# Spectral convolution, causal attention and top-two mixture-of-experts block

A Trainium2 kernel in raw Bass, and a series of changes to it. Each change is traced through the code, then its result is given.

The kernel keeps all 4096 tokens in SBUF as `x`, with a channel-major copy `xc`, and runs the five engines as separate programs ordered only by counting semaphores. A first phase builds the time embedding, the mixing weights and their norm, applies group normalisation to `xc`, and computes the truncated spectrum `spec`. A software-pipelined loop over 16 batches then adds the inverse transform, does layer normalisation, causal attention and router logits, with each of the eight PSUM banks handed between the tensor engine and its readers by a pair of semaphores, or two pairs for `psT2`. The vector engine picks the top two experts per token, and the scalar engine supplies the exponential. A last loop over 8 experts and 8 tiles of 512 tokens runs up-projection, Gelu into `h` and down-projection, and the vector engine adds each weighted result into `x` before one DMA stores it.

## The inputs

The reference program's inputs, by name, type and shape:

~~~text
x: float32 [16, 16, 16, 256]
L0_conv_t: float32 [16]
L0_conv_weights1: float32 [16, 16, 16, 2]
L0_conv_ke_weights: float32 [4, 8, 32]
L0_conv_ke_bias: float32 [1, 1, 32]
L1_attn_W_q: float32 [256, 256]
L1_attn_W_k: float32 [256, 256]
L1_attn_W_v: float32 [256, 256]
L1_attn_W_o: float32 [256, 256]
L1_ffn_router_w: float32 [256, 8]
L1_ffn_w_fc: float32 [8, 256, 1024]
L1_ffn_w_proj: float32 [8, 1024, 256]
~~~

## The kernel

This version passes the check below.

~~~python
from contextlib import ExitStack
import numpy as np
import concourse.bass as bass
from concourse import mybir
F32 = mybir.dt.float32
ALU = mybir.AluOpType
ACT = mybir.ActivationFunctionType
AX_X = mybir.AxisListType.X
P = 128
B, HT, WI, D = 16, 16, 16, 256
TOK = B * HT * WI
SEQ = HT * WI
NT = TOK // P
DH = D // P
MODES = 16
MC = 2 * MODES
NG = WI * MC // P
HEADS, MIDCH = 4, 32
GN_EPS, LN_EPS = 1e-5, 1e-5
E, DFF = 8, 1024
FC = DFF // P
TT = 512
NTT = TOK // TT
MASKED = -1e30
MAGIC = 1.5 * 2.0 ** 23
TWO_PI = 2.0 * np.pi
PI_LOW = 3.1415925
def two_pi_parts():
    parts, rest = [], TWO_PI
    for _ in range(3):
        step = 2.0 ** (np.floor(np.log2(rest)) - 8)
        parts.append(float(np.floor(rest / step) * step))
        rest -= parts[-1]
    return parts + [float(np.float32(rest))]
def constants():
    l = np.arange(D)
    x = np.arange(MODES)
    angle = 2 * np.pi * np.outer(l, x) / D
    dft = np.stack([np.cos(angle), -np.sin(angle)], axis=-1).reshape(D, MC)
    weight = np.where(x == 0, 1.0, 2.0)[:, None] / D
    idft = np.stack([np.cos(angle.T) * weight, -np.sin(angle.T) * weight], axis=1).reshape(MC, D)
    same_mode = np.repeat(np.repeat(np.eye(MODES), 2, 0), 2, 1)
    c, c2 = np.arange(MC)[:, None] % 2, np.arange(MC)[None, :] % 2
    sign_r = np.where((c == 1) & (c2 == 0), -1.0, 1.0)
    sign_i = np.where((c == 0) & (c2 == 1), 1.0, -1.0)
    masks = np.stack([same_mode * sign_r, same_mode * sign_i, same_mode * (c == 0)], axis=1)
    masks = np.tile(masks, (4, 1, 1))
    q, k = np.arange(P)[:, None], np.arange(P)[None, :]
    causal = np.concatenate([np.zeros((P, P)), np.where(k <= q, 0.0, MASKED)], axis=1)
    half = MIDCH // 2
    steps = -np.float32(np.log(10000.0)) * np.arange(half, dtype=np.float32) / np.float32(half)
    freqs = np.exp(steps.astype(np.float64)).astype(np.float32)
    angles = np.stack([np.tile(freqs, 2), np.repeat([1.0, 0.0], half), np.repeat([0.0, 1.0], half)], axis=1)
    f = np.float32
    return {
        "c_dft": dft.astype(f), "c_idft": idft.astype(f), "c_masks": masks.astype(f),
        "c_causal": causal.astype(f), "c_ident": np.eye(P, dtype=f),
        "c_group": np.kron(np.eye(P // 8), np.full((8, 8), 1 / 8)).astype(f),
        "c_angles": angles.astype(f),
    }
def hybrid_block(nc, x_tok_d, x_ch_d, t_d, mixr_w_d, mixi_w_d, temb_rw_d, temb_iw_d, bias_d, wq_d, wk_d, wv_d, wo_t_d,
                 router_d, w_fc_d, w_proj_d, c_dft_d, c_idft_d, c_masks_d, c_causal_d, c_ident_d, c_group_d,
                 c_angles_d, out_d):
    with ExitStack() as ctx:
        def sb(name, shape, dt=F32):
            return ctx.enter_context(nc.sbuf_tensor(name, shape, dt))
        def ps(name):
            return ctx.enter_context(nc.psum_tensor(name, [P, 512], F32))
        def sem(name):
            return ctx.enter_context(nc.semaphore(name))
        x = sb("x", [P, NT, D])
        xc = sb("xc", [P, DH, TOK])
        ident = sb("ident", [P, P])
        causal = sb("causal", [P, SEQ])
        dft = sb("dft", [P, DH, MC])
        idft = sb("idft", [MC, D])
        masks = sb("masks", [P, 3, MC])
        group = sb("group", [P, P])
        angles = sb("angles", [MIDCH, 3])
        wq, wk, wv, wo_t = (sb(n, [P, DH, D]) for n in ("wq", "wk", "wv", "wo_t"))
        router = sb("router", [P, DH, E])
        mixr_w = sb("mixr_w", [P, NG, WI, 2])
        mixi_w = sb("mixi_w", [P, NG, WI, 2])
        mix_r = sb("mix_r", [P, NG, WI, MODES, 2])
        mix_i = sb("mix_i", [P, NG, WI, MODES, 2])
        mix_abs = sb("mix_abs", [P, NG, WI, MODES, 2])
        sq = sb("sq", [P, NG * WI, 2])
        wabs = sb("wabs", [P, NG * WI])
        temb_rw = sb("temb_rw", [MIDCH, P])
        temb_iw = sb("temb_iw", [MIDCH, P])
        bias = sb("bias", [P, 2])
        t_row = sb("t_row", [MIDCH, HT])
        ang = sb("ang", [MIDCH, 4, HT])
        emb = sb("emb", [MIDCH, HT])
        temb = sb("temb", [P, 2, HT])
        tsq = sb("tsq", [P, 2, HT])
        tabs = sb("tabs", [P, HT])
        inv = sb("inv", [P, NG * HT])
        gst = sb("gst", [P, 8, 6])
        gmv = sb("gmv", [P, 8, 2])
        ggm = sb("ggm", [P, 8, 2])
        gtmp = sb("gtmp", [P, 3, 8])
        zr = sb("zr", [P, NG, B, HT])
        zi = sb("zi", [P, NG, B, HT])
        spec = sb("spec", [MC, TOK])
        qk_w = sb("qk_w", [P, DH, D])
        vo_w = sb("vo_w", [P, DH, D])
        spec_b = sb("spec_b", [MC, SEQ])
        st1, st2 = sb("st1", [P, 2, 6]), sb("st2", [P, 2, 6])
        mv1, mv2 = sb("mv1", [P, 2, 2]), sb("mv2", [P, 2, 2])
        rs1, rs2 = sb("rs1", [P, 2]), sb("rs2", [P, 2])
        xn = sb("xn", [P, 2, D])
        xn2 = sb("xn2", [P, 2, D])
        xn_t = sb("xn_t", [P, DH, SEQ])
        xn2_t = sb("xn2_t", [P, DH, SEQ])
        g_t = sb("g_t", [P, DH, SEQ])
        v_b = sb("v_b", [P, 2, D])
        s_b = sb("s_b", [P, 3 * P])
        p_b = sb("p_b", [P, 3 * P])
        p_t = sb("p_t", [P, 3 * P])
        nmax = sb("nmax", [P, 2])
        rsum = sb("rsum", [P, 2])
        rinv = sb("rinv", [P, 2])
        logits = sb("logits", [P, NT, E])
        hot = sb("hot", [P, 4, NT, E])
        top = sb("top", [P, 4, NT])
        combine = sb("combine", [P, NT, E])
        fc = sb("fc", [P, DH, DFF])
        proj = sb("proj", [P, FC, D])
        h = sb("h", [P, FC, TT])
        psT1, psT2, psG, psV, psS, psP, psO, psI = banks = [ps(n) for n in (
            "psT1", "psT2", "psG", "psV", "psS", "psP", "psO", "psI")]
        ld_emb, ld_x, ld_qkvo, ld_gn, ld_conv, ld_attn = (
            sem(n) for n in ("ld_emb", "ld_x", "ld_qkvo", "ld_gn", "ld_conv", "ld_attn"))
        ld_xc = [sem(f"ld_xc{c}") for c in range(4)]
        emb_step, emb_ready, sin_ready, temb_mm, temb_step, temb_ready = (
            sem(n) for n in ("emb_step", "emb_ready", "sin_ready", "temb_mm", "temb_step", "temb_ready"))
        mix_built, wabs_step, wabs_ready, norm_mm, inv_step, inv_ready = (
            sem(n) for n in ("mix_built", "wabs_step", "wabs_ready", "norm_mm", "inv_step", "inv_ready"))
        qkvo_mm, qkvo_ready = sem("qkvo_mm"), sem("qkvo_ready")
        gn_step, gn_stats, gn_mm, gn_done = (sem(n) for n in ("gn_step", "gn_stats", "gn_mm", "gn_done"))
        dft_mm, z_ready, mix_mm, spec_ready = (sem(n) for n in ("dft_mm", "z_ready", "mix_mm", "spec_ready"))
        spec_copied, idft_mm, x1_ready, ln1_step, xn_ready = (
            sem(n) for n in ("spec_copied", "idft_mm", "x1_ready", "ln1_step", "xn_ready"))
        t1_mm, xnt_ready, g_mm, gt_ready, v_mm, v_ready, s_mm = (
            sem(n) for n in ("t1_mm", "xnt_ready", "g_mm", "gt_ready", "v_mm", "v_ready", "s_mm"))
        s_masked, nmax_ready, probs_ready, pt_mm, pt_ready, pv_mm, rinv_ready = (
            sem(n) for n in ("s_masked", "nmax_ready", "probs_ready", "pt_mm", "pt_ready", "pv_mm", "rinv_ready"))
        x2_ready, ln2_step, xn2_ready, t2_mm, xn2t_ready, r_mm, logits_ready, xn2t_kept = (
            sem(n) for n in ("x2_ready", "ln2_step", "xn2_ready", "t2_mm", "xn2t_ready", "r_mm", "logits_ready", "xn2t_kept"))
        csel_ready, top_exp = sem("csel_ready"), sem("top_exp")
        idle = sb("idle", [P, 1])
        power, power_ready = sb("power", [P, 2, NG * WI]), sem("power_ready")
        gn_rs, rs1_ready, rs2_ready = sem("gn_rs"), sem("rs1_ready"), sem("rs2_ready")
        csel = sb("csel", [P, 4])
        rank = sb("rank", [P, NT, E])
        top_step, ld_w, up_mm, h_ready, down_mm, added, out_done = (
            sem(n) for n in ("top_step", "ld_w", "up_mm", "h_ready", "down_mm", "added", "out_done"))
        block = ctx.enter_context(nc.Block())
        @block.sync
        def _(sp):
            sp.dma_start(t_row[:, :], t_d.rearrange("(a t) -> a t", a=1).broadcast_to([MIDCH, HT])).then_inc(ld_emb, 16)
            sp.dma_start(angles[:, :], c_angles_d).then_inc(ld_emb, 16)
            sp.dma_start(temb_rw[:, :], temb_rw_d).then_inc(ld_emb, 16)
            sp.dma_start(temb_iw[:, :], temb_iw_d).then_inc(ld_emb, 16)
            sp.dma_start(bias[:, :], bias_d).then_inc(ld_emb, 16)
            sp.dma_start(group[:, :], c_group_d).then_inc(ld_gn, 16)
            for c in range(4):
                n = TOK // 4
                sp.dma_start(xc[:, :, c * n:(c + 1) * n],
                             x_ch_d.rearrange("(h p) n -> p h n", p=P)[:, :, c * n:(c + 1) * n]).then_inc(ld_xc[c], 16)
            sp.dma_start(x[:, :, :], x_tok_d.rearrange("(n p) d -> p n d", p=P)).then_inc(ld_x, 16)
            with sp.Fori(0, E) as e:
                sp.wait_ge(down_mm, e * (4 * NTT))
                sp.dma_start(fc[:, :, :], w_fc_d[bass.ds(e, 1)].rearrange("a (h p) f -> p (a h) f", p=P)).then_inc(ld_w, 16)
                sp.dma_start(proj[:, :, :], w_proj_d[bass.ds(e, 1)].rearrange("a (c p) d -> p (a c) d", p=P)).then_inc(ld_w, 16)
            sp.wait_ge(added, E * NTT * 4)
            sp.dma_start(out_d.rearrange("(n p) d -> p n d", p=P), x[:, :, :]).then_inc(out_done, 16)
            sp.wait_ge(out_done, 16)
        @block.gpsimd
        def _(pool):
            nc.gpsimd.memset(power[:, 0, :], 0.5).then_inc(power_ready, 1)
            nc.gpsimd.memset(power[:, 1, :], -0.5).then_inc(power_ready, 1)
            pool.wait_ge(power_ready, 2)
            pool.wait_ge(ld_conv, 16 * 4)
            for src, dst, m in ((mixr_w, mix_r, 0), (mixi_w, mix_i, 1)):
                for g in range(NG):
                    nc.gpsimd.tensor_tensor(
                        dst[:, g], src[:, g].unsqueeze(2).broadcast_to([P, WI, MODES, 2]),
                        masks[:, m].rearrange("p (a x c) -> p a x c", a=1, c=2).broadcast_to([P, WI, MODES, 2]),
                        ALU.mult).then_inc(mix_built, 1)
            pool.wait_ge(wabs_step, 2)
            nc.gpsimd.tensor_tensor(wabs[:, :], wabs[:, :], power[:, 0, :], ALU.pow).then_inc(wabs_ready, 1)
            pool.wait_ge(wabs_ready, 1)
            for g in range(NG):
                nc.gpsimd.tensor_tensor(
                    mix_abs[:, g], wabs[:, g * WI:(g + 1) * WI].rearrange("p (o x c) -> p o x c", x=1, c=1).broadcast_to([P, WI, MODES, 2]),
                    masks[:, 2].rearrange("p (a x c) -> p a x c", a=1, c=2).broadcast_to([P, WI, MODES, 2]),
                    ALU.mult).then_inc(mix_built, 1)
            pool.wait_ge(temb_step, 4)
            nc.gpsimd.tensor_tensor(tabs[:, :], tabs[:, :], power[:, 0, 0:HT], ALU.pow).then_inc(temb_ready, 1)
            with pool.Fori(0, 4) as c:
                pool.wait_ge(gn_step, c * 7 + 7)
                nc.gpsimd.tensor_tensor(gtmp[:, 2, :], gtmp[:, 2, :], power[:, 1, 0:8], ALU.pow).then_inc(gn_rs, 1)
            def rsqrt(b, rs, step, ready):
                pool.wait_ge(step, b * 5 + 5)
                nc.gpsimd.tensor_tensor(rs[:, :], rs[:, :], power[:, 1, 0:2], ALU.pow).then_inc(ready, 1)
            def copy_spec(b):
                pool.wait_ge(idft_mm, b)
                nc.gpsimd.tensor_copy(spec_b[:, :], spec[:, bass.ds(b * SEQ, SEQ)]).then_inc(spec_copied, 1)
            ln1, ln2 = (rs1, ln1_step, rs1_ready), (rs2, ln2_step, rs2_ready)
            pool.wait_ge(spec_ready, WI)
            nc.gpsimd.tensor_copy(spec_b[:, :], spec[:, 0:SEQ]).then_inc(spec_copied, 1)
            copy_spec(1)
            rsqrt(0, *ln1)
            copy_spec(2)
            rsqrt(1, *ln1)
            with pool.Fori(2, B - 1) as k:
                copy_spec(k + 1)
                rsqrt(k, *ln1)
                rsqrt(k - 2, *ln2)
            rsqrt(B - 1, *ln1)
            rsqrt(B - 3, *ln2)
            rsqrt(B - 2, *ln2)
            rsqrt(B - 1, *ln2)
        @block.scalar
        def _(act):
            act.dma_start(mixr_w[:, :, :, :], mixr_w_d).then_inc(ld_conv, 16)
            act.dma_start(mixi_w[:, :, :, :], mixi_w_d).then_inc(ld_conv, 16)
            act.dma_start(masks[:, :, :], c_masks_d).then_inc(ld_conv, 16)
            act.dma_start(dft[:, :, :], c_dft_d.rearrange("(h p) m -> p h m", p=P)).then_inc(ld_conv, 16)
            for dst, src in ((wq, wq_d), (wk, wk_d), (wv, wv_d), (wo_t, wo_t_d)):
                act.dma_start(dst[:, :, :], src.rearrange("(h p) d -> p h d", p=P)).then_inc(ld_qkvo, 16)
            act.dma_start(ident[:, :], c_ident_d).then_inc(ld_attn, 16)
            act.dma_start(idft[:, :], c_idft_d).then_inc(ld_attn, 16)
            act.dma_start(causal[:, :], c_causal_d).then_inc(ld_attn, 16)
            act.dma_start(router[:, :, :], router_d.rearrange("(h p) e -> p h e", p=P)).then_inc(ld_attn, 16)
            act.wait_ge(emb_ready, 1)
            nc.scalar.activation(emb[:, :], ang[:, 0, :], ACT.Sin).then_inc(sin_ready, 1)
            for w, bank in ((qk_w, psG), (vo_w, psV)):
                act.wait_ge(qkvo_mm, 1 if w is qk_w else 2)
                nc.scalar.activation(w[:, :, :], bank[:, :], ACT.Copy).then_inc(qkvo_ready, 1)
            def front(b):
                act.wait_ge(t1_mm, b + 1)
                if not isinstance(b, int) or b > 0:
                    act.wait_ge(s_mm, b)
                nc.scalar.activation(xn_t[:, :, :], psT1[:, :], ACT.Copy).then_inc(xnt_ready, 1)
                act.wait_ge(g_mm, b + 1)
                nc.scalar.activation(g_t[:, :, :], psG[:, :], ACT.Copy, scale=float(D) ** -0.5).then_inc(gt_ready, 1)
            def values(b):
                act.wait_ge(v_mm, b + 1)
                if not isinstance(b, int) or b > 0:
                    act.wait_ge(pv_mm, b)
                nc.scalar.activation(v_b[:, :, :], psV[:, :], ACT.Copy).then_inc(v_ready, 1)
            def softmax(b):
                act.wait_ge(nmax_ready, b + 1)
                if not isinstance(b, int) or b > 0:
                    act.wait_ge(pt_mm, b)
                    act.wait_ge(rinv_ready, b)
                nc.scalar.activation(p_b[:, 0:P], s_b[:, 0:P], ACT.Exp, bias=nmax[:, 0:1],
                                     accum_out=rsum[:, 0:1]).then_inc(probs_ready, 1)
                nc.scalar.activation(p_b[:, P:3 * P], s_b[:, P:3 * P], ACT.Exp, bias=nmax[:, 1:2],
                                     accum_out=rsum[:, 1:2]).then_inc(probs_ready, 1)
            front(0)
            values(0)
            softmax(0)
            with act.Fori(1, B) as b:
                front(b)
                values(b)
                softmax(b)
            act.wait_ge(top_step, 13)
            nc.scalar.activation(top[:, 3, :], top[:, 2, :], ACT.Exp).then_inc(top_exp, 1)
            with act.Fori(0, E * NTT) as n:
                for f in range(FC):
                    act.wait_ge(up_mm, n * FC + f + 1)
                    if f == 0:
                        act.wait_ge(down_mm, n * 4)
                    nc.scalar.activation(h[:, f, :], banks[f % 4][:, :], ACT.Gelu).then_inc(h_ready, 1)
        @block.vector
        def _(dve):
            steps = [0]
            def link(ins):
                steps[0] += 1
                ins.then_inc(emb_step, 1)
                dve.wait_ge(emb_step, steps[0])
            v = nc.vector
            def alone(s, value):
                dve.wait_ge(s, value)
                v.memset(idle[:, :], 0.0)
            dve.wait_ge(ld_emb, 16 * 5)
            a, turns, near = ang[:, 0, :], ang[:, 1, :], ang[:, 2, :]
            link(v.tensor_scalar(a, t_row[:, :], angles[:, 0:1], None, ALU.mult))
            link(v.tensor_scalar(turns, a, 1 / TWO_PI, MAGIC, ALU.mult, ALU.add))
            link(v.tensor_scalar(turns, turns, MAGIC, None, ALU.subtract))
            for part in two_pi_parts():
                link(v.scalar_tensor_tensor(a, turns, -part, a, ALU.mult, ALU.add))
            link(v.tensor_scalar(a, a, PI_LOW, -PI_LOW, ALU.min, ALU.max))
            link(v.scalar_tensor_tensor(near, a, -1.0, a, ALU.mult, ALU.min))
            link(v.tensor_scalar(near, near, np.pi / 2, angles[:, 2:3], ALU.add, ALU.mult))
            v.scalar_tensor_tensor(a, a, angles[:, 1:2], near, ALU.mult, ALU.add).then_inc(emb_ready, 1)
            dve.wait_ge(ld_conv, 16 * 4)
            flat = mixr_w[:, :, :, :].rearrange("p g o c -> p (g o) c")
            v.tensor_tensor(sq[:, :, :], flat, flat, ALU.mult).then_inc(wabs_step, 1)
            dve.wait_ge(wabs_step, 1)
            v.tensor_tensor(wabs[:, :], sq[:, :, 0], sq[:, :, 1], ALU.add).then_inc(wabs_step, 1)
            dve.wait_ge(temb_mm, 1)
            for c in range(2):
                v.tensor_scalar(temb[:, c, :], psT1[:, c * HT:(c + 1) * HT], bias[:, c:c + 1], None,
                                ALU.add).then_inc(temb_step, 1)
            dve.wait_ge(temb_step, 2)
            v.tensor_tensor(tsq[:, :, :], temb[:, :, :], temb[:, :, :], ALU.mult).then_inc(temb_step, 1)
            dve.wait_ge(temb_step, 3)
            v.tensor_tensor(tabs[:, :], tsq[:, 0, :], tsq[:, 1, :], ALU.add).then_inc(temb_step, 1)
            dve.wait_ge(norm_mm, 1)
            v.tensor_scalar(inv[:, :], psI[:, 0:NG * HT], 1e-12, 1.0, ALU.add, ALU.max).then_inc(inv_step, 1)
            dve.wait_ge(inv_step, 1)
            v.reciprocal(inv[:, :], inv[:, :]).then_inc(inv_ready, 1)
            PER = 7
            for c in range(4):
                dve.wait_ge(ld_xc[c], 16)
                tiles = [(b, hh) for b in range(4) for hh in range(DH)]
                for j, (b, hh) in enumerate(tiles):
                    ins = v.bn_stats(gst[:, j, :], xc[:, hh, c * 1024 + b * SEQ:c * 1024 + (b + 1) * SEQ])
                ins.then_inc(gn_step, 1)
                dve.wait_ge(gn_step, c * PER + 1)
                for j in range(8):
                    ins = v.bn_aggr(gmv[:, j, :], gst[:, j, :])
                ins.then_inc(gn_step, 1)
                dve.wait_ge(gn_step, c * PER + 2)
                mean, var = gmv[:, :, 0], gmv[:, :, 1]
                v.tensor_tensor(gtmp[:, 0, :], mean, mean, ALU.mult).then_inc(gn_step, 1)
                dve.wait_ge(gn_step, c * PER + 3)
                v.tensor_tensor(var, var, gtmp[:, 0, :], ALU.add).then_inc(gn_stats, 1)
                dve.wait_ge(gn_mm, c + 1)
                v.tensor_copy(ggm[:, :, :], psT2[:, 0:16]).then_inc(gn_step, 1)
                dve.wait_ge(gn_step, c * PER + 4)
                v.tensor_tensor(gtmp[:, 1, :], ggm[:, :, 0], ggm[:, :, 0], ALU.mult).then_inc(gn_step, 1)
                dve.wait_ge(gn_step, c * PER + 5)
                v.tensor_tensor(gtmp[:, 2, :], ggm[:, :, 1], gtmp[:, 1, :], ALU.subtract).then_inc(gn_step, 1)
                dve.wait_ge(gn_step, c * PER + 6)
                v.tensor_scalar(gtmp[:, 2, :], gtmp[:, 2, :], GN_EPS, None, ALU.add).then_inc(gn_step, 1)
                dve.wait_ge(gn_rs, c + 1)
                for j, (b, hh) in enumerate(tiles):
                    at = xc[:, hh, c * 1024 + b * SEQ:c * 1024 + (b + 1) * SEQ]
                    v.tensor_scalar(at, at, ggm[:, j, 0:1], gtmp[:, 2, j:j + 1], ALU.subtract,
                                    ALU.mult).then_inc(gn_done, 1)
            dve.wait_ge(temb_ready, 1)
            for g in range(NG):
                dve.wait_ge(dft_mm, g + 1)
                for z, c in ((zr, 0), (zi, 1)):
                    v.tensor_tensor(z[:, g, :, :], banks[g][:, 0:B * HT],
                                    temb[:, c:c + 1, :].broadcast_to([P, B, HT]), ALU.mult).then_inc(z_ready, 1)
            dve.wait_ge(inv_ready, 1)
            for o in range(WI):
                og, j = o // 4, o % 4
                if j == 0:
                    dve.wait_ge(mix_mm, og + 1)
                rows = slice(32 * j, 32 * j + 32)
                v.tensor_tensor(spec[:, :].rearrange("p (b t o) -> p b t o", b=B, o=WI)[:, :, :, o],
                                banks[4 + og][rows, 0:B * HT],
                                inv[rows, og * HT:(og + 1) * HT].unsqueeze(1).broadcast_to([32, B, HT]),
                                ALU.mult).then_inc(spec_ready, 1)
            def norm(b, rows, st, mv, rs, outs, step, rs_ready, ready, read, first):
                for s in range(2):
                    v.bn_stats(st[:, s, :], rows[:, s, :]).then_inc(step, 1)
                alone(step, b * 5 + 2)
                for s in range(2):
                    v.bn_aggr(mv[:, s, :], st[:, s, :]).then_inc(step, 1)
                dve.wait_ge(step, b * 5 + 4)
                v.tensor_scalar(rs[:, :], mv[:, :, 1], LN_EPS, None, ALU.add).then_inc(step, 1)
                dve.wait_ge(rs_ready, b + 1)
                if not first:
                    dve.wait_ge(read, b)
                for s in range(2):
                    v.tensor_scalar(outs[:, s, :], rows[:, s, :], mv[:, s, 0:1], rs[:, s:s + 1],
                                    ALU.subtract, ALU.mult).then_inc(ready, 1)
            def tiles_of(b):
                return x[:, bass.ds(b * 2, 2), :]
            def conv_out(b, first=False):
                dve.wait_ge(idft_mm, b + 1)
                v.tensor_tensor(tiles_of(b), psI[:, :], tiles_of(b), ALU.add).then_inc(x1_ready, 1)
                alone(x1_ready, b + 1)
                norm(b, tiles_of(b), st1, mv1, rs1, xn, ln1_step, rs1_ready, xn_ready, t1_mm, first)
            def mask_and_max(b, first=False):
                dve.wait_ge(s_mm, b + 1)
                if not first:
                    dve.wait_ge(probs_ready, b * 2)
                v.tensor_tensor(s_b[:, 0:P], psS[:, 0:P], causal[:, P:2 * P], ALU.add).then_inc(s_masked, 1)
                v.tensor_tensor(s_b[:, P:3 * P], psS[:, P:3 * P], causal[:, :], ALU.add).then_inc(s_masked, 1)
                dve.wait_ge(s_masked, b * 2 + 2)
                v.tensor_reduce(nmax[:, 0:1], s_b[:, 0:P], AX_X, ALU.max, negate=True)
                v.tensor_reduce(nmax[:, 1:2], s_b[:, P:3 * P], AX_X, ALU.max, negate=True).then_inc(nmax_ready, 1)
            def probs_out(b):
                dve.wait_ge(pt_mm, b + 1)
                v.tensor_copy(p_t[:, :], psP[:, 0:3 * P]).then_inc(pt_ready, 1)
                dve.wait_ge(probs_ready, b * 2 + 2)
                v.reciprocal(rinv[:, :], rsum[:, :]).then_inc(rinv_ready, 1)
            def attn_out(b, first=False):
                dve.wait_ge(pv_mm, b + 1)
                dve.wait_ge(rinv_ready, b + 1)
                rows = tiles_of(b)
                for s in range(2):
                    v.scalar_tensor_tensor(rows[:, s, :], psO[:, s * D:(s + 1) * D], rinv[:, s:s + 1], rows[:, s, :],
                                           ALU.mult, ALU.add).then_inc(x2_ready, 1)
                alone(x2_ready, b * 2 + 2)
                norm(b, rows, st2, mv2, rs2, xn2, ln2_step, rs2_ready, xn2_ready, t2_mm, first)
            def router_in(b, first=False):
                dve.wait_ge(t2_mm, b + 1)
                if not first:
                    dve.wait_ge(r_mm, b)
                v.tensor_copy(xn2_t[:, :, :], psT2[:, :]).then_inc(xn2t_ready, 1)
                dve.wait_ge(xn2t_ready, b + 1)
                v.tensor_copy(xc[:, :, bass.ds(b * SEQ, SEQ)], xn2_t[:, :, :]).then_inc(xn2t_kept, 1)
            def logits_out(b):
                dve.wait_ge(r_mm, b + 1)
                v.tensor_copy(logits[:, bass.ds(b * 2, 2), :], psT2[:, 0:2 * E]).then_inc(logits_ready, 1)
            dve.wait_ge(ld_x, 16)
            dve.wait_ge(ld_attn, 16 * 4)
            conv_out(0, True)
            conv_out(1)
            mask_and_max(0, True)
            probs_out(0)
            conv_out(2)
            attn_out(0, True)
            mask_and_max(1)
            router_in(0, True)
            logits_out(0)
            probs_out(1)
            conv_out(3)
            attn_out(1)
            mask_and_max(2)
            with dve.Fori(3, B - 1) as k:
                router_in(k - 2)
                logits_out(k - 2)
                probs_out(k - 1)
                conv_out(k + 1)
                attn_out(k - 1)
                mask_and_max(k)
            router_in(B - 3)
            logits_out(B - 3)
            probs_out(B - 2)
            attn_out(B - 2)
            mask_and_max(B - 1)
            router_in(B - 2)
            logits_out(B - 2)
            probs_out(B - 1)
            attn_out(B - 1)
            router_in(B - 1)
            logits_out(B - 1)
            stp = [0]
            def then(ins):
                stp[0] += 1
                ins.then_inc(top_step, 1)
                dve.wait_ge(top_step, stp[0])
            dve.wait_ge(logits_ready, B)
            for e in range(E):
                ins = v.memset(rank[:, :, e], float(E - e))
            then(ins)
            def wide(a):
                return a.unsqueeze(2).broadcast_to([P, NT, E])
            l1 = logits[:, :, :]
            for n in range(2):
                best, key, one, cand = top[:, n, :], top[:, 2, :], hot[:, n], hot[:, 2]
                then(v.tensor_reduce(best, l1, AX_X, ALU.max))
                then(v.tensor_tensor(cand, l1, wide(best), ALU.is_equal))
                then(v.tensor_tensor(cand, cand, rank[:, :, :], ALU.mult))
                then(v.tensor_reduce(key, cand, AX_X, ALU.max))
                then(v.tensor_tensor(one, cand, wide(key), ALU.is_equal))
                if n == 0:
                    then(v.scalar_tensor_tensor(hot[:, 3], one, -3e38, l1, ALU.mult, ALU.add))
                    l1 = hot[:, 3]
            then(v.tensor_tensor(top[:, 2, :], top[:, 1, :], top[:, 0, :], ALU.subtract))
            dve.wait_ge(top_exp, 1)
            then(v.tensor_scalar(top[:, 0, :], top[:, 3, :], 1.0, None, ALU.add))
            then(v.reciprocal(top[:, 0, :], top[:, 0, :]))
            then(v.tensor_tensor(top[:, 1, :], top[:, 3, :], top[:, 0, :], ALU.mult))
            then(v.tensor_tensor(hot[:, 0], hot[:, 0], wide(top[:, 0, :]), ALU.mult))
            then(v.tensor_tensor(hot[:, 1], hot[:, 1], wide(top[:, 1, :]), ALU.mult))
            then(v.tensor_tensor(combine[:, :, :], hot[:, 0], hot[:, 1], ALU.add))
            with dve.Fori(0, E) as e:
                with dve.Fori(0, NTT) as m:
                    for s in range(4):
                        dve.wait_ge(down_mm, (e * NTT + m) * 4 + s + 1)
                        row = x[:, bass.ds(m * 4 + s, 1), :].rearrange("p a d -> p (a d)")
                        v.tensor_copy(csel[:, s:s + 1], combine[:, bass.ds(m * 4 + s, 1), bass.ds(e, 1)].rearrange("p a d -> p (a d)")).then_inc(csel_ready, 1)
                        dve.wait_ge(csel_ready, (e * NTT + m) * 4 + s + 1)
                        v.scalar_tensor_tensor(row, banks[4 + s][:, 0:D], csel[:, s:s + 1], row, ALU.mult, ALU.add).then_inc(added, 1)
        @block.tensor
        def _(pe):
            mm = nc.tensor.matmul
            pe.wait_ge(ld_qkvo, 16 * 4)
            for w, m, bank in ((wq, wk, psG), (wv, wo_t, psV)):
                for a in range(DH):
                    for e in range(DH):
                        ins = mm(bank[:, a * D:(a + 1) * D], w[:, e, a * P:(a + 1) * P], m[:, e, :],
                                 start=(e == 0), stop=(e == DH - 1))
                ins.then_inc(qkvo_mm, 1)
            pe.wait_ge(ld_emb, 16 * 5)
            pe.wait_ge(sin_ready, 1)
            mm(psT1[:, 0:HT], temb_rw[:, :], emb[:, :], start=True, stop=True)
            mm(psT1[:, HT:2 * HT], temb_iw[:, :], emb[:, :], start=True, stop=True).then_inc(temb_mm, 1)
            pe.wait_ge(mix_built, 3 * NG)
            pe.wait_ge(temb_ready, 1)
            for og in range(NG):
                for g in range(NG):
                    ins = mm(psI[:, og * HT:(og + 1) * HT],
                             mix_abs[:, g, og * 4:(og + 1) * 4].rearrange("p o x c -> p (o x c)"), tabs[:, :],
                             start=(g == 0), stop=(g == NG - 1))
            ins.then_inc(norm_mm, 1)
            pe.wait_ge(ld_gn, 16)
            with pe.Fori(0, 4) as c:
                pe.wait_ge(gn_stats, c + 1)
                mm(psT2[:, 0:16], group[:, :], gmv[:, :, :], start=True, stop=True).then_inc(gn_mm, 1)
            pe.wait_ge(ld_conv, 16 * 4)
            pe.wait_ge(gn_done, NT)
            pe.wait_ge(qkvo_ready, 2)
            for g in range(NG):
                for j in range(4):
                    for hh in range(DH):
                        ins = mm(banks[g][32 * j:32 * j + 32, 0:B * HT], dft[:, hh, :],
                                 xc[:, hh, :].rearrange("p (n i) -> p i n", i=WI)[:, 4 * g + j, :],
                                 start=(hh == 0), stop=(hh == DH - 1))
                ins.then_inc(dft_mm, 1)
            pe.wait_ge(inv_ready, 1)
            for og in range(NG):
                for g in range(NG):
                    for n, (w, z) in enumerate(((mix_r, zr), (mix_i, zi))):
                        if og == 0:
                            pe.wait_ge(z_ready, 2 * g + n + 1)
                        ins = mm(banks[4 + og][:, 0:B * HT],
                                 w[:, g, og * 4:(og + 1) * 4].rearrange("p o x c -> p (o x c)"),
                                 z[:, g].rearrange("p b t -> p (b t)"), start=(g == 0 and n == 0),
                                 stop=(g == NG - 1 and n == 1))
                ins.then_inc(mix_mm, 1)
            pe.wait_ge(ld_attn, 16 * 4)
            def idft_of(b, first=False):
                pe.wait_ge(spec_copied, b + 1)
                if not first:
                    pe.wait_ge(x1_ready, b)
                for s in range(2):
                    ins = mm(psI[:, s * D:(s + 1) * D], spec_b[:, s * P:(s + 1) * P], idft[:, :], start=True, stop=True)
                ins.then_inc(idft_mm, 1)
            def transposes(b, rows, bank, ready, done, bank_read, first=False):
                pe.wait_ge(ready, b * 2 + 2)
                if not first:
                    pe.wait_ge(bank_read, b)
                for hh in range(DH):
                    for s in range(2):
                        ins = nc.tensor.transpose(bank[:, hh * SEQ + s * P:hh * SEQ + (s + 1) * P],
                                                  rows[:, s, hh * P:(hh + 1) * P], ident[:, :])
                ins.then_inc(done, 1)
            def project(b, first=False):
                pe.wait_ge(xnt_ready, b + 1)
                if not first:
                    pe.wait_ge(gt_ready, b)
                for a in range(DH):
                    for hh in range(DH):
                        ins = mm(psG[:, a * SEQ:(a + 1) * SEQ], qk_w[:, hh, a * P:(a + 1) * P], xn_t[:, hh, :],
                                 start=(hh == 0), stop=(hh == DH - 1))
                ins.then_inc(g_mm, 1)
                if not first:
                    pe.wait_ge(v_ready, b)
                for s in range(2):
                    for hh in range(DH):
                        ins = mm(psV[:, s * D:(s + 1) * D], xn_t[:, hh, s * P:(s + 1) * P], vo_w[:, hh, :],
                                 start=(hh == 0), stop=(hh == DH - 1))
                ins.then_inc(v_mm, 1)
            def route(b, first=False):
                pe.wait_ge(xn2t_ready, b + 1)
                for s in range(2):
                    for hh in range(DH):
                        ins = mm(psT2[:, s * E:(s + 1) * E], xn2_t[:, hh, s * P:(s + 1) * P],
                                 router[:, hh, :], start=(hh == 0), stop=(hh == DH - 1))
                ins.then_inc(r_mm, 1)
            def scores(b, first=False):
                pe.wait_ge(gt_ready, b + 1)
                if not first:
                    pe.wait_ge(s_masked, b * 2)
                for s in range(2):
                    for hh in range(DH):
                        ins = mm(psS[:, s * P:(2 * s + 1) * P], g_t[:, hh, s * P:(s + 1) * P],
                                 xn_t[:, hh, 0:(s + 1) * P], start=(hh == 0), stop=(hh == DH - 1))
                ins.then_inc(s_mm, 1)
            def probs_t(b, first=False):
                pe.wait_ge(probs_ready, b * 2 + 2)
                if not first:
                    pe.wait_ge(pt_ready, b)
                for n in range(3):
                    ins = nc.tensor.transpose(psP[:, n * P:(n + 1) * P], p_b[:, n * P:(n + 1) * P], ident[:, :])
                ins.then_inc(pt_mm, 1)
            def attend(b, first=False):
                pe.wait_ge(pt_ready, b + 1)
                pe.wait_ge(v_ready, b + 1)
                if not first:
                    pe.wait_ge(x2_ready, b * 2)
                mm(psO[:, 0:D], p_t[:, 0:P], v_b[:, 0, :], start=True, stop=True)
                mm(psO[:, D:2 * D], p_t[:, P:2 * P], v_b[:, 0, :], start=True, stop=False)
                mm(psO[:, D:2 * D], p_t[:, 2 * P:3 * P], v_b[:, 1, :], start=False, stop=True).then_inc(pv_mm, 1)
            t1 = (xn, psT1, xn_ready, t1_mm, xnt_ready)
            t2 = (xn2, psT2, xn2_ready, t2_mm, logits_ready)
            idft_of(0, True)
            transposes(0, *t1, True)
            project(0, True)
            idft_of(1)
            scores(0, True)
            transposes(1, *t1)
            project(1)
            probs_t(0, True)
            idft_of(2)
            attend(0, True)
            scores(1)
            transposes(2, *t1)
            transposes(0, *t2, True)
            project(2)
            route(0, True)
            probs_t(1)
            idft_of(3)
            attend(1)
            scores(2)
            with pe.Fori(3, B - 1) as k:
                transposes(k, *t1)
                transposes(k - 2, *t2)
                project(k)
                route(k - 2)
                probs_t(k - 1)
                idft_of(k + 1)
                attend(k - 1)
                scores(k)
            transposes(B - 1, *t1)
            transposes(B - 3, *t2)
            project(B - 1)
            route(B - 3)
            probs_t(B - 2)
            attend(B - 2)
            scores(B - 1)
            transposes(B - 2, *t2)
            route(B - 2)
            probs_t(B - 1)
            attend(B - 1)
            transposes(B - 1, *t2)
            route(B - 1)
            pe.wait_ge(logits_ready, B)
            pe.wait_ge(x2_ready, 2 * B)
            pe.wait_ge(xn2t_kept, B)
            with pe.Fori(0, E) as e:
                with pe.Fori(0, NTT) as m:
                    pe.wait_ge(ld_w, e * 32 + 32)
                    for f in range(FC):
                        if f >= 4:
                            pe.wait_ge(h_ready, (e * NTT + m) * FC + f - 3)
                        for hh in range(DH):
                            ins = mm(banks[f % 4][:, :], fc[:, hh, f * P:(f + 1) * P], xc[:, hh, bass.ds(m * TT, TT)],
                                     start=(hh == 0), stop=(hh == DH - 1))
                        ins.then_inc(up_mm, 1)
                    pe.wait_ge(h_ready, (e * NTT + m) * FC + FC)
                    for s in range(4):
                        pe.wait_ge(added, (e * NTT + m) * 4)
                        for f in range(FC):
                            ins = mm(banks[4 + s][:, 0:D], h[:, f, s * P:(s + 1) * P], proj[:, f, :],
                                     start=(f == 0), stop=(f == FC - 1))
                        ins.then_inc(down_mm, 1)
def laid_out(i):
    f = {n: np.asarray(a) for n, a in i.items()}
    flat = f["x"].reshape(TOK, D)
    w = f["L0_conv_weights1"]
    swapped = w[..., ::-1]
    mixr = np.stack([w, swapped], axis=3)
    mixi = np.stack([swapped, w], axis=3)
    def rows(a):
        return np.ascontiguousarray(a.transpose(0, 2, 3, 1, 4).reshape(NG, P, WI, 2).transpose(1, 0, 2, 3))
    ke = f["L0_conv_ke_weights"]
    temb_w = []
    for c in range(2):
        full = np.zeros((HEADS, MIDCH // HEADS, HEADS, MODES, 2), ke.dtype)
        for hd in range(HEADS):
            full[hd, :, hd] = ke[hd, :, c::2, None]
        temb_w.append(full.reshape(MIDCH, P))
    kb = f["L0_conv_ke_bias"].reshape(MODES, 2)
    bias = np.broadcast_to(kb[None, :, None, :], (4, MODES, 2, 2)).reshape(P, 2)
    return {
        "x_tok": flat, "x_ch": flat.T, "t": f["L0_conv_t"], "mixr_w": rows(mixr), "mixi_w": rows(mixi),
        "temb_rw": temb_w[0], "temb_iw": temb_w[1], "bias": bias, "wq": f["L1_attn_W_q"], "wk": f["L1_attn_W_k"],
        "wv": f["L1_attn_W_v"], "wo_t": f["L1_attn_W_o"].T, "router": f["L1_ffn_router_w"],
        "w_fc": f["L1_ffn_w_fc"], "w_proj": f["L1_ffn_w_proj"],
    }
def kernel(**inputs):
    import concourse.bacc as bacc
    from concourse.bass_utils import run_bass_kernel_spmd
    nc = bacc.Bacc("TRN2", target_bir_lowering=False, num_devices=1)
    arrays, args = {}, []
    for name, a in {**laid_out(inputs), **constants()}.items():
        a = np.ascontiguousarray(a)
        arrays["in_" + name] = a
        args.append(nc.dram_tensor("in_" + name, a.shape, mybir.dt.from_np(a.dtype), kind="ExternalInput").ap())
    args.append(nc.dram_tensor("out", (TOK, D), F32, kind="ExternalOutput").ap())
    hybrid_block(nc, *args)
    r = run_bass_kernel_spmd(nc, [arrays], core_ids=[0])
    return r.results[0]["out"].reshape(B, HT, WI, D)
~~~

## The check

Each version is built for the chip and then run in the instruction-level simulator with its race detector on. The run must end, and the outputs must be finite and agree with the reference within bounds. A version can fail by a data race (a PSUM bank conflict among them), a semaphore race, a deadlock, NaN or inf, wrong values, a read of memory that it has not written, or a refusal by the build. The simulator fills memory that was never written with NaN and refuses most reads of bytes that still belong to an earlier tile.

## Change 1, to the kernel above

~~~diff
--- before.py
+++ after.py
@@ -149,7 +149,6 @@
         x2_ready, ln2_step, xn2_ready, t2_mm, xn2t_ready, r_mm, logits_ready, xn2t_kept = (
             sem(n) for n in ("x2_ready", "ln2_step", "xn2_ready", "t2_mm", "xn2t_ready", "r_mm", "logits_ready", "xn2t_kept"))
         csel_ready, top_exp = sem("csel_ready"), sem("top_exp")
-        idle = sb("idle", [P, 1])
         power, power_ready = sb("power", [P, 2, NG * WI]), sem("power_ready")
         gn_rs, rs1_ready, rs2_ready = sem("gn_rs"), sem("rs1_ready"), sem("rs2_ready")
         csel = sb("csel", [P, 4])
@@ -285,8 +284,9 @@
                 dve.wait_ge(emb_step, steps[0])
             v = nc.vector
             def alone(s, value):
+                value = value if isinstance(value, int) else dve.snap(value)
+                dve.wait_ge(ld_emb, 16 * 5)
                 dve.wait_ge(s, value)
-                v.memset(idle[:, :], 0.0)
             dve.wait_ge(ld_emb, 16 * 5)
             a, turns, near = ang[:, 0, :], ang[:, 1, :], ang[:, 2, :]
             link(v.tensor_scalar(a, t_row[:, :], angles[:, 0:1], None, ALU.mult))
@@ -360,7 +360,7 @@
                                 banks[4 + og][rows, 0:B * HT],
                                 inv[rows, og * HT:(og + 1) * HT].unsqueeze(1).broadcast_to([32, B, HT]),
                                 ALU.mult).then_inc(spec_ready, 1)
-            def norm(b, rows, st, mv, rs, outs, step, rs_ready, ready, read, first):
+            def norm(b, rows, st, mv, rs, outs, step, rs_ready, ready):
                 for s in range(2):
                     v.bn_stats(st[:, s, :], rows[:, s, :]).then_inc(step, 1)
                 alone(step, b * 5 + 2)
@@ -369,8 +369,6 @@
                 dve.wait_ge(step, b * 5 + 4)
                 v.tensor_scalar(rs[:, :], mv[:, :, 1], LN_EPS, None, ALU.add).then_inc(step, 1)
                 dve.wait_ge(rs_ready, b + 1)
-                if not first:
-                    dve.wait_ge(read, b)
                 for s in range(2):
                     v.tensor_scalar(outs[:, s, :], rows[:, s, :], mv[:, s, 0:1], rs[:, s:s + 1],
                                     ALU.subtract, ALU.mult).then_inc(ready, 1)
@@ -380,7 +378,9 @@
                 dve.wait_ge(idft_mm, b + 1)
                 v.tensor_tensor(tiles_of(b), psI[:, :], tiles_of(b), ALU.add).then_inc(x1_ready, 1)
                 alone(x1_ready, b + 1)
-                norm(b, tiles_of(b), st1, mv1, rs1, xn, ln1_step, rs1_ready, xn_ready, t1_mm, first)
+                if not first:
+                    dve.wait_ge(t1_mm, b)
+                norm(b, tiles_of(b), st1, mv1, rs1, xn, ln1_step, rs1_ready, xn_ready)
             def mask_and_max(b, first=False):
                 dve.wait_ge(s_mm, b + 1)
                 if not first:
@@ -403,7 +403,9 @@
                     v.scalar_tensor_tensor(rows[:, s, :], psO[:, s * D:(s + 1) * D], rinv[:, s:s + 1], rows[:, s, :],
                                            ALU.mult, ALU.add).then_inc(x2_ready, 1)
                 alone(x2_ready, b * 2 + 2)
-                norm(b, rows, st2, mv2, rs2, xn2, ln2_step, rs2_ready, xn2_ready, t2_mm, first)
+                if not first:
+                    dve.wait_ge(t2_mm, b)
+                norm(b, rows, st2, mv2, rs2, xn2, ln2_step, rs2_ready, xn2_ready)
             def router_in(b, first=False):
                 dve.wait_ge(t2_mm, b + 1)
                 if not first:
~~~

The change deletes `idle` and the memset in `alone`, which now snaps non-integer values and waits on `ld_emb` before `s`, and it moves the `t1_mm` and `t2_mm` waits ahead of `norm`. Two things are to be checked: whether every `bn_stats` and `bn_aggr` still starts after the writes it reads have finished, and whether the earlier `t1_mm` and `t2_mm` waits can always be met.

`conv_out` calls `alone(x1_ready, b + 1)`, and `x1_ready` rises once per batch, when the add into `tiles_of(b)` completes. `attn_out` calls `alone(x2_ready, b * 2 + 2)`, with one increment per `s`. `norm` calls `alone(step, b * 5 + 2)`; a batch raises `step` five times, so 5b + 2 means both `bn_stats` have written `st`. The `ld_emb` wait for 80 was already required ahead of the first vector instruction. The vector queue is strict FIFO, so each `bn_stats` or `bn_aggr` behind the wait on `s` starts after those writes.

`t1_mm` reaches b through `transposes(b - 1, *t1)`, issued ahead of `idft_of(b)`. Matmuls complete in program order, and `conv_out(b)` has already waited for `idft_mm` of b + 1. `t2_mm` of b was already awaited by `router_in(b - 1)`, which precedes `attn_out(b)`: `router_in(0)` before `attn_out(1)`, `router_in(k - 2)` before `attn_out(k - 1)`, `router_in(B - 3)` before `attn_out(B - 2)`, `router_in(B - 2)` before `attn_out(B - 1)`. Both moved waits are met when reached.

Verdict: it passes the check.

Result: the version passed the check.

## Change 2, to the kernel above

~~~diff
--- before.py
+++ after.py
@@ -171,10 +171,10 @@
                              x_ch_d.rearrange("(h p) n -> p h n", p=P)[:, :, c * n:(c + 1) * n]).then_inc(ld_xc[c], 16)
             sp.dma_start(x[:, :, :], x_tok_d.rearrange("(n p) d -> p n d", p=P)).then_inc(ld_x, 16)
             with sp.Fori(0, E) as e:
-                sp.wait_ge(down_mm, e * (4 * NTT))
+                sp.wait_ge(down_mm, e * (4 * NTT) + 1)
                 sp.dma_start(fc[:, :, :], w_fc_d[bass.ds(e, 1)].rearrange("a (h p) f -> p (a h) f", p=P)).then_inc(ld_w, 16)
                 sp.dma_start(proj[:, :, :], w_proj_d[bass.ds(e, 1)].rearrange("a (c p) d -> p (a c) d", p=P)).then_inc(ld_w, 16)
-            sp.wait_ge(added, E * NTT * 4)
+            sp.wait_ge(added, E * NTT * 4 + 1)
             sp.dma_start(out_d.rearrange("(n p) d -> p n d", p=P), x[:, :, :]).then_inc(out_done, 16)
             sp.wait_ge(out_done, 16)
         @block.gpsimd
@@ -274,7 +274,7 @@
                 for f in range(FC):
                     act.wait_ge(up_mm, n * FC + f + 1)
                     if f == 0:
-                        act.wait_ge(down_mm, n * 4)
+                        act.wait_ge(down_mm, n * 4 + 1)
                     nc.scalar.activation(h[:, f, :], banks[f % 4][:, :], ACT.Gelu).then_inc(h_ready, 1)
         @block.vector
         def _(dve):
@@ -480,7 +480,7 @@
             with dve.Fori(0, E) as e:
                 with dve.Fori(0, NTT) as m:
                     for s in range(4):
-                        dve.wait_ge(down_mm, (e * NTT + m) * 4 + s + 1)
+                        dve.wait_ge(down_mm, (e * NTT + m) * 4 + s + 2)
                         row = x[:, bass.ds(m * 4 + s, 1), :].rearrange("p a d -> p (a d)")
                         v.tensor_copy(csel[:, s:s + 1], combine[:, bass.ds(m * 4 + s, 1), bass.ds(e, 1)].rearrange("p a d -> p (a d)")).then_inc(csel_ready, 1)
                         dve.wait_ge(csel_ready, (e * NTT + m) * 4 + s + 1)
@@ -488,6 +488,8 @@
         @block.tensor
         def _(pe):
             mm = nc.tensor.matmul
+            pe.sem_inc(down_mm, 1)
+            pe.sem_inc(added, 1)
             pe.wait_ge(ld_qkvo, 16 * 4)
             for w, m, bank in ((wq, wk, psG), (wv, wo_t, psV)):
                 for a in range(DH):
@@ -654,7 +656,7 @@
                         ins.then_inc(up_mm, 1)
                     pe.wait_ge(h_ready, (e * NTT + m) * FC + FC)
                     for s in range(4):
-                        pe.wait_ge(added, (e * NTT + m) * 4)
+                        pe.wait_ge(added, (e * NTT + m) * 4 + 1)
                         for f in range(FC):
                             ins = mm(banks[4 + s][:, 0:D], h[:, f, s * P:(s + 1) * P], proj[:, f, :],
                                      start=(f == 0), stop=(f == FC - 1))
~~~

The change has the tensor engine raise `down_mm` and `added` by one at its start and adds one to the waits on them. Two things are to be checked: whether every wait on `down_mm` and `added` is shifted to match the extra count, and whether `added` may take increments from both the tensor and vector engines without leaving any wait's meaning in doubt.

`down_mm` is waited on in three places: `sp.wait_ge(down_mm, e * (4 * NTT) + 1)`, `act.wait_ge(down_mm, n * 4 + 1)` and the vector engine's `(e * NTT + m) * 4 + s + 2`. `added` is waited on in two: the sync engine's `E * NTT * 4 + 1`, which is 257, and the tensor engine's `(e * NTT + m) * 4 + 1`. Each is one above its former threshold. Group s of tile T carries `down_mm` from 1 + 4T + s to 4T + s + 2, the value the vector engine asks for.

The tensor engine adds 1 to `added` once, and the vector engine adds 1 for each of 256 updates. A wait for V + 1 therefore needs V vector updates, in whatever order the increments land: 257 needs all 256, and 4T + 1 needs the 4T updates of earlier tiles. Both `pe.sem_inc` lines stand ahead of the tensor engine's first wait, so they depend on no other engine, and the opening waits for 1 are met.

Verdict: it passes the check.

Result: the version passed the check.

## Change 3, on top of change 1

~~~diff
--- before.py
+++ after.py
@@ -267,7 +267,7 @@
                 front(b)
                 values(b)
                 softmax(b)
-            act.wait_ge(top_step, 13)
+            act.wait_ge(top_step, 12)
             nc.scalar.activation(top[:, 3, :], top[:, 2, :], ACT.Exp).then_inc(top_exp, 1)
             with act.Fori(0, E * NTT) as n:
                 for f in range(FC):
@@ -284,7 +284,6 @@
                 dve.wait_ge(emb_step, steps[0])
             v = nc.vector
             def alone(s, value):
-                value = value if isinstance(value, int) else dve.snap(value)
                 dve.wait_ge(ld_emb, 16 * 5)
                 dve.wait_ge(s, value)
             dve.wait_ge(ld_emb, 16 * 5)
~~~

The change lowers the scalar engine's `top_step` wait from 13 to 12 and passes `alone`'s value to `wait_ge` without `dve.snap`. Two things are to be checked: whether the `wait_ge` in `alone` receives the right value in the `Fori` loop without a snap, and whether a `top_step` of 12 means that the subtraction into `top[:, 2, :]` has finished before `Exp` reads it.

In the `Fori` body `alone` receives `b + 1`, `b * 5 + 2` and `b * 2 + 2`, with b equal to `k + 1` or `k - 1`. Without the snap the expression goes straight into `dve.wait_ge(s, value)`, the form that `dve.wait_ge(step, b * 5 + 4)` in `norm` uses. At k = 3, `conv_out(4)` asks for `x1_ready` of 5 and `ln1_step` of 22, the right counts. This place holds.

`then` raises `top_step` once per call. The `rank` memsets give 1. Pass n = 0 makes six calls, to 7, and pass n = 1 makes five, to 12, ending with the `is_equal` into `one`. The subtraction into `top[:, 2, :]` is the thirteenth. A count of 12 therefore releases two instructions together: the subtraction on the vector engine and `Exp` on the scalar engine. No semaphore stands between the write of `top[:, 2, :]` and its read by `Exp`. Until the subtraction lands, that row holds `key` from pass n = 1, so `Exp` can read rank keys: a data race on `top`.

Verdict: it fails with a data race.

Result: the version failed with a data race.

~~~text
RaceCondition: Single-core race (core 0)
READ(top) without proper synchronization with prior op WRITE(top) which is DVE instruction #599, but this READ is only synchronized with DVE instructions through #598.
Prior Instruction I-858 : DVE TensorTensor wait:S[top_step]>=12 out=[dt.float32@top_set+64:[[128, 128], [1, 32]]] in=[dt.float32@top_set+32:[[128, 128], [1, 32]], dt.float32@top_set:[[128, 128], [1, 32]]] op=AluOpType.subtract  update:S[top_step]++1
Current Instruction I-219 : ACT Activation wait:S[top_step]>=12 out=[dt.float32@top_set+96:[[128, 128], [1, 32]]] in=[dt.float32@top_set+64:[[128, 128], [1, 32]], 0, 1, 0] func=ActivationFunctionType.Exp  update:S[top_exp]++1
~~~

## Change 4, to the kernel above

~~~diff
--- before.py
+++ after.py
@@ -369,8 +369,6 @@
                 dve.wait_ge(step, b * 5 + 4)
                 v.tensor_scalar(rs[:, :], mv[:, :, 1], LN_EPS, None, ALU.add).then_inc(step, 1)
                 dve.wait_ge(rs_ready, b + 1)
-                if not first:
-                    dve.wait_ge(read, b)
                 for s in range(2):
                     v.tensor_scalar(outs[:, s, :], rows[:, s, :], mv[:, s, 0:1], rs[:, s:s + 1],
                                     ALU.subtract, ALU.mult).then_inc(ready, 1)
~~~

The change removes from `norm` the wait on `read`, that is `t1_mm` or `t2_mm`, before `outs` is written. Two things are to be checked: whether `idft_mm` reaching `b + 1` means that the transposes of the previous `xn` have finished, and whether the `t2_mm` wait in `router_in` precedes each overwrite of `xn2` with a high enough count.

`norm` in `conv_out(b)` rewrites `xn`, last read by `transposes(b - 1, *t1)`. The tensor engine's program puts those ahead of `idft_of(b)`: `transposes(0, *t1, True)` before `idft_of(1)`, `transposes(1, *t1)` before `idft_of(2)`, `transposes(2, *t1)` before `idft_of(3)`, and `transposes(k, *t1)` before `idft_of(k + 1)` up to b = 15. A transpose is a matmul in transpose mode, and the Trainium skill's page "TensorE: Matmul & The Clock Gate" states that matmuls start and complete in program order. `conv_out(b)` waits for `idft_mm` of b + 1, so the reads of `xn` are over.

`xn2` is read by `transposes(b - 1, *t2)`, which brings `t2_mm` to b. `router_in(b - 1)` waits for exactly b and precedes `attn_out(b)` on the vector queue: `router_in(0)` before `attn_out(1)`, `router_in(k - 2)` before `attn_out(k - 1)`, `router_in(B - 3)` before `attn_out(B - 2)`, `router_in(B - 2)` before `attn_out(B - 1)`. Every overwrite of `xn2` is covered.

Verdict: it passes the check.

Result: the version passed the check.
